# A change to a kernel

A Trainium2 kernel in Tile for eight cores. Each change is traced through the code before it is run; then its result is given, and at the end why.

## The inputs

From the reference program:

~~~python
kernel_name = 'mk_prb_d1_jaxref_r8_34d001'
_drawn_inputs = setup_float32
def setup_float32(seed: int=0):
    np.random.seed(seed)
    _w = jnp.asarray
    def _L0_attn_setup():
        import jax, jax.numpy as jnp
        import numpy as np
        B, T, D = (1, 256, 512)
        H, G = (32, 8)
        HD = D // H
        REP = H // G
        KV_DIM = 2 * HD * G
        key = jax.random.key(0)
        k0, k1, k2, k3 = jax.random.split(key, 4)
        x = jax.random.normal(k0, (B, T, D), dtype=jnp.float32)
        Wq = jax.random.normal(k1, (D, D), dtype=jnp.float32) * 0.02
        Wkv = jax.random.normal(k2, (D, KV_DIM), dtype=jnp.float32) * 0.02
        Wo = jax.random.normal(k3, (D, D), dtype=jnp.float32) * 0.02
        bo = jnp.zeros((D,), dtype=jnp.float32)
        return {'x': x, 'Wq': Wq, 'Wkv': Wkv, 'Wo': Wo, 'bo': bo}
    _L0_attn_in = _L0_attn_setup()
    def _L0_ffn_setup():
        import jax, jax.numpy as jnp
        import numpy as np
        H = 512
        I = 256
        E = 16
        TOPK = 4
        SI = 256
        key = jax.random.key(0)
        ks = jax.random.split(key, 9)
        s = 0.02
        return {'hidden_states': jax.random.normal(ks[0], (2, 256, H), dtype=jnp.float32), 'gate_w': jax.random.normal(ks[1], (E, H), dtype=jnp.float32) * s, 'bias': jnp.zeros((E,), dtype=jnp.float32), 'Wg': jax.random.normal(ks[2], (E, I, H), dtype=jnp.float32) * s, 'Wu': jax.random.normal(ks[3], (E, I, H), dtype=jnp.float32) * s, 'Wd': jax.random.normal(ks[4], (E, H, I), dtype=jnp.float32) * s, 'Sg': jax.random.normal(ks[5], (SI, H), dtype=jnp.float32) * s, 'Su': jax.random.normal(ks[6], (SI, H), dtype=jnp.float32) * s, 'Sd': jax.random.normal(ks[7], (H, SI), dtype=jnp.float32) * s}
    _L0_ffn_in = _L0_ffn_setup()
    _d = {'L0_attn_x': _L0_attn_in['x'], 'L0_attn_Wq': _L0_attn_in['Wq'], 'L0_attn_Wkv': _L0_attn_in['Wkv'], 'L0_attn_Wo': _L0_attn_in['Wo'], 'L0_attn_bo': _L0_attn_in['bo'], 'L0_ffn_gate_w': _L0_ffn_in['gate_w'], 'L0_ffn_bias': _L0_ffn_in['bias'], 'L0_ffn_Wg': _L0_ffn_in['Wg'], 'L0_ffn_Wu': _L0_ffn_in['Wu'], 'L0_ffn_Wd': _L0_ffn_in['Wd'], 'L0_ffn_Sg': _L0_ffn_in['Sg'], 'L0_ffn_Su': _L0_ffn_in['Su'], 'L0_ffn_Sd': _L0_ffn_in['Sd']}
    _x0 = _d['L0_attn_x']
    _d['L0_attn_x'] = jax.random.normal(jax.random.fold_in(jax.random.key(0), 1), (4, 256, 512), dtype=_x0.dtype)
    del _x0
    return _d
def setup_float32(seed=0):
    import zlib
    import numpy as np
    out = dict(_drawn_inputs(seed))
    spreads = {'L0_attn_bo': (0.0, 0.1), 'L0_ffn_bias': (0.0, 0.53)}
    factors = {'L0_attn_Wq': 8.0,
     'L0_ffn_gate_w': 4.329,
     'L0_ffn_Wg': 3.313,
     'L0_ffn_Wu': 3.262,
     'L0_ffn_Wd': 3.241}
    for name, (base, spread) in spreads.items():
        noise = np.random.default_rng([zlib.crc32(name.encode()), seed]).standard_normal(out[name].shape)
        drawn = base * np.exp(spread * noise) if base else spread * noise
        out[name] = jnp.asarray(drawn.astype(out[name].dtype))
    for name, factor in factors.items():
        out[name] = (out[name] * factor).astype(out[name].dtype)
    return out
def setup_inputs():
    return {k: jnp.asarray(v).astype(jnp.bfloat16) for k, v in setup_float32(0).items()}
~~~

## The kernel

This version passes the check below.

~~~python
from concourse import bass, mybir
from concourse.libnrt import PhysicalAddress, get_dma_mask_from_physical, logical_to_physical_core_id
BF = mybir.dt.bfloat16
F32 = mybir.dt.float32
ACT = mybir.ActivationFunctionType
ALU = mybir.AluOpType
AX = mybir.AxisListType
POOL = mybir.EngineType.Pool
GROUPS = [list(range(8))]
ALL8 = ("core_a", "core_b", "hbm")
FOLD_ENGINES = 8
ENGINES = {POOL, mybir.EngineType.PE, mybir.EngineType.Activation, mybir.EngineType.DVE}
def input_shard_spec():
    return {
        "L0_attn_Wq": (None, "hbm"),
        "L0_attn_Wkv": (None, ALL8),
        "L0_attn_Wo": ("hbm", None),
        "L0_ffn_Wg": (ALL8, None, None),
        "L0_ffn_Wu": (ALL8, None, None),
        "L0_ffn_Wd": (ALL8, None, None),
        "L0_ffn_Sg": (ALL8, None),
        "L0_ffn_Su": (ALL8, None),
        "L0_ffn_Sd": (None, ALL8),
    }
def core(arm, r):
    lg = arm.logical - arm.logical % 8 + r
    phys = logical_to_physical_core_id(lg, arm.node_id_4, trn_type="TRN2")
    return PhysicalAddress.from_phys(phys, node_id=arm.node_id_4)
def kernel(tc, ins, outs):
    nc = tc.nc
    pe, dve, act, pool, sp = nc.tensor, nc.vector, nc.scalar, nc.gpsimd, nc.sync
    x, Wq, Wkv, Wo, bo = (ins["L0_attn_" + n] for n in ("x", "Wq", "Wkv", "Wo", "bo"))
    gw, bias, Wg, Wu, Wd, Sg, Su, Sd = (
        ins["L0_ffn_" + n] for n in ("gate_w", "bias", "Wg", "Wu", "Wd", "Sg", "Su", "Sd"))
    out = outs[0]
    with (
        tc.sbuf_pool(name="sb", bufs=1) as sb,
        tc.sbuf_pool(name="wk", bufs=3) as wk,
        tc.psum_pool(name="ps", bufs=1) as ps,
        tc.tile_pool(name="dram", bufs=1, space=bass.MemoryType.DRAM) as dram,
    ):
        def mm():
            return ps.tile([128, 512], F32, name="mm", tag="mm", bufs=3)
        def mmT():
            return ps.tile([128, 2, 4, 128], BF, name="mm", tag="mm", bufs=3)
        def small(shape, dt):
            return ps.tile(shape, dt, name="sm", tag="sm", bufs=1)
        x2 = [sb.tile([128, 2, 512], BF, name=f"x{b}") for b in range(4)]
        sp.dma_start(out=x2[0][:, 0, :], in_=x[0, 0:128, :])
        act.dma_start(out=x2[0][:, 1, :], in_=x[0, 128:256, :])
        sp.dma_start(out=x2[1][:], in_=x[1].rearrange("(j p) h -> p j h", p=128))
        sp.dma_start(out=x2[2][:], in_=x[2].rearrange("(j p) h -> p j h", p=128))
        sp.dma_start(out=x2[3][:], in_=x[3].rearrange("(j p) h -> p j h", p=128))
        bias_bc = sb.tile([128, 16], BF, name="bias_bc")
        pid_pe = pe.partition_id()
        pid_pool = pool.partition_id()
        wT = {}
        for e in range(2):
            for n in ("g", "u"):
                wT[n, e] = sb.tile([128, 4, 256], BF, name=f"T_{n}{e}")
            wT["d", e] = sb.tile([128, 2, 512], BF, name=f"T_d{e}")
        misc = sb.tile([128, 4, 128], BF, name="misc")
        wkvg = sb.tile([128, 4, 48], BF, name="wkvg")
        wq_sb = sb.tile([128, 4, 256], BF, name="wq_sb")
        xT = sb.tile([128, 4, 1024], BF, name="xT")
        sp.dma_start_transpose(out=wT["g", 0][:], in_=Wg[0])
        sp.dma_start_transpose(out=wT["u", 0][:], in_=Wu[0])
        sp.dma_start(out=wkvg[:, :, 0:32], in_=Wkv[:, :].rearrange("(k p) c -> p k c", p=128))
        sp.dma_start_transpose(out=misc[:, :, 64:96], in_=Sg[:, :])
        sp.dma_start_transpose(out=misc[:, :, 96:128], in_=Su[:, :])
        sp.dma_start(out=wq_sb[:], in_=Wq[:, :].rearrange("(k p) c -> p k c", p=128))
        sp.dma_start_transpose(out=wT["g", 1][:], in_=Wg[1])
        sp.dma_start_transpose(out=wT["u", 1][:], in_=Wu[1])
        sp.dma_start_transpose(out=wkvg[:, :, 32:48], in_=gw[:, :])
        for b in range(4):
            sp.dma_start_transpose(out=xT[:, :, 256 * b:256 * b + 256], in_=x[b])
        sp.dma_start(out=bias_bc[:], in_=bias[:].partition_broadcast(128))
        for e in range(2):
            sp.dma_start_transpose(out=wT["d", e][:], in_=Wd[e])
        sd_nat = sb.tile([128, 4, 4, 32], BF, name="sd_nat")
        sp.dma_start(out=sd_nat[:, :, 0, :], in_=Sd[:, :].rearrange("(k p) i -> p k i", p=128))
        wo_sb = sb.tile([128, 2, 512], BF, name="wo_sb")
        sp.dma_start(out=wo_sb[:], in_=Wo[:, :].rearrange("(k p) h -> p k h", p=128))
        bo_bc = sb.tile([128, 512], BF, name="bo_bc")
        sp.dma_start(out=bo_bc[:], in_=bo[:].partition_broadcast(128))
        xo = sb.tile([128, 2, 512], BF, name="xo")
        pid_sp = sp.partition_id()
        sp.dma_start(out=xo[:], in_=x[bass.ds(pid_sp // 2, 1), :, :].rearrange("b (j p) h -> p (b j) h", p=128))
        ident = sb.tile([128, 128], BF, name="ident")
        mhalf = sb.tile([128, 2], F32, name="mhalf")
        causal = sb.tile([128, 256], BF, name="causal")
        ones = sb.tile([128, 128], BF, name="ones")
        hmask = sb.tile([128, 2], F32, name="hmask")
        selc = sb.tile([128, 2], BF, name="selc")
        nmx = [[sb.tile([128, 4, 32], BF, name=f"nmx{m}{q}") for q in range(2)] for m in range(2)]
        vaug = sb.tile([128, 8, 17], BF, name="vaug")
        warm = sb.tile([128, 1], F32, name="warm")
        dve.memset(ident[:], 0.0)
        dve.memset(causal[:], 0.0)
        dve.memset(warm[:], 0.0)
        dve.memset(ones[:], 1.0)
        fin = [sb.tile([128, 512], BF, name=f"fin{t}") for t in range(8)]
        for t in range(4):
            dve.memset(fin[t][:], 0.0)
        act.activation(warm[:], warm[:], ACT.Exp)
        pool.affine_select(out=ident[:], in_=ident[:], compare_op=ALU.not_equal, fill=1.0, base=0,
                           pattern=[[-1, 128]], channel_multiplier=1)
        pool.affine_select(out=causal[:, 128:256], in_=causal[:, 128:256], compare_op=ALU.is_ge, fill=-1e30, base=0,
                           pattern=[[-1, 128]], channel_multiplier=1)
        pool.memset(mhalf[:], -0.5)
        sel = sb.tile([128, 4], F32, name="sel")
        sel_id = sb.tile([128, 128], BF, name="sel_id")
        pool.memset(sel[:], 0.0)
        pool.memset(sel[:, bass.ds(pid_pool // 2, 1)], 1.0)
        for m in range(2):
            for q in range(2):
                pool.memset(nmx[m][q][:], 0.0)
        pool.memset(vaug[:, :, 16:17], 1.0)
        xnT = sb.tile([128, 8, 4, 128], BF, name="xnT")
        mv = sb.tile([128, 8, 2], F32, name="mv")
        rstd = sb.tile([128, 8], F32, name="rstd")
        nmr = sb.tile([128, 8], F32, name="nmr")
        xn = [sb.tile([128, 512], BF, name=f"xn{t}") for t in range(8)]
        def stats(t):
            st = wk.tile([128, 6], F32, name="st")
            dve.bn_stats(st[:], x2[t // 2][:, t % 2, :])
            dve.bn_aggr(mv[:, t, :], st[:])
        def stats_act(t):
            junk = wk.tile([128, 512], BF, name="junk")
            ex2 = wk.tile([128, 1], F32, name="ex2")
            act.activation(junk[:], x2[t // 2][:, t % 2, :], ACT.Copy, scale=1.0 / 512, accum_out=mv[:, t, 0:1])
            act.activation(junk[:], x2[t // 2][:, t % 2, :], ACT.Square, scale=512.0 ** -0.5, accum_out=ex2[:])
            return ex2
        def var_act(t, ex2):
            dve.scalar_tensor_tensor(mv[:, t, 1:2], mv[:, t, 0:1], mv[:, t, 0:1], ex2[:], ALU.mult, ALU.subtract,
                                     reverse1=True)
        def rs(b):
            R = slice(2 * b, 2 * b + 2)
            ve = wk.tile([128, 2], F32, name="ve")
            pool.tensor_scalar(ve[:], mv[:, R, 1], 1e-5, 0.0, ALU.add, ALU.add)
            pool.tensor_tensor(rstd[:, R], ve[:], mhalf[:], ALU.pow)
            pool.tensor_tensor(nmr[:, R], mv[:, R, 0], rstd[:, R], ALU.mult)
        def norm(eng, t):
            eng.tensor_scalar(xn[t][:], x2[t // 2][:, t % 2, :], rstd[:, t:t + 1], nmr[:, t:t + 1], ALU.mult, ALU.subtract)
        def tr(t, copy=act.copy):
            b = 1 + t % 3
            pt = ps.tile([128, 2, 4, 128], BF, name=f"S{b}", tag=f"S{b}", bufs=1)
            for k in range(4):
                pe.transpose(pt[:, 0, k, :], xn[t][:, k * 128:(k + 1) * 128], ident[:])
            copy(xnT[:, t], pt[:, 0])
        zT = sb.tile([128, 4, 1024], BF, name="zT")
        class GateUp:
            def __init__(self, hh, e, i):
                self.hh, self.e, self.i = hh, e, i
            def _mm(self, w, p=None, tiles=(0, 4)):
                p = mm() if p is None else p
                a, b = tiles
                for k in range(4):
                    pe.matmul(p[:, 128 * a:128 * b], wT[w, self.e][:, k, 128 * self.i:128 * self.i + 128],
                              xnT[:, 4 * self.hh + a:4 * self.hh + b, k, :], start=k == 0, stop=k == 3)
                return p
            def half(self, w, p, tiles):
                p = self._mm(w, p, tiles)
                if w == "g":
                    self.pg = p
                else:
                    self.pu = p
            def g(self):
                self.pg = self._mm("g")
            def u(self):
                self.pu = self._mm("u")
            def first(self):
                t = wk.tile([128, 512], F32, name="t")
                self.a = wk.tile([128, 512], F32, name="a")
                act.activation(t[:], self.pg[:], ACT.Tanh, scale=0.5)
                dve.scalar_tensor_tensor(self.a[:], t[:], 1.0, self.pg[:], ALU.add, ALU.mult)
                return self
            def first_act(self):
                self.t = wk.tile([128, 512], BF, name="tb")
                self.gb = wk.tile([128, 512], BF, name="gb")
                act.activation(self.t[:], self.pg[:], ACT.Tanh, scale=0.5)
                act.copy(self.gb[:], self.pg[:])
            def second_act(self):
                self.ub = wk.tile([128, 512], BF, name="ub")
                act.copy(self.ub[:], self.pu[:])
            def finish(self):
                cols = slice(512 * self.hh, 512 * self.hh + 512)
                a = wk.tile([128, 512], BF, name="ab")
                dve.scalar_tensor_tensor(a[:], self.t[:], 1.0, self.gb[:], ALU.add, ALU.mult)
                dve.tensor_tensor(zT[:, 2 * self.e + self.i, cols], a[:], self.ub[:], ALU.mult)
            def second(self):
                cols = slice(512 * self.hh, 512 * self.hh + 512)
                dve.tensor_tensor(zT[:, 2 * self.e + self.i, cols], self.a[:], self.pu[:], ALU.mult)
                return self
        cwb = sb.tile([128, 2, 1024], BF, name="cwb")
        def weigh(eng, hh, e, i):
            cols = slice(512 * hh, 512 * hh + 512)
            z = zT[:, 2 * e + i, cols]
            eng.tensor_tensor(z, z, cwb[:, e, cols], ALU.mult)
        km = sb.tile([128, 2, 2, 256], BF, name="km")
        zs = sb.tile([128, 2, 128], BF, name="zs")
        qT = sb.tile([128, 2, 256], BF, name="qT")
        def kv(hh):
            pk = mm()
            for k in range(4):
                pe.matmul(pk[:], misc[:, k, :], xnT[:, 4 * hh:4 * hh + 4, k, :], start=k == 0, stop=k == 3)
            ks = wk.tile([128, 512], BF, name="ks")
            act.copy(ks[:], pk[:])
            return ks
        def kmask(engs, hh, ks):
            for j, eng in enumerate(engs):
                eng.tensor_tensor(
                    km[64 * j:64 * j + 64, hh], ks[0:64, 256 * j:256 * j + 256].unsqueeze(1).to_broadcast([64, 2, 256]),
                    hmask[0:64].unsqueeze(2).to_broadcast([64, 2, 256]), ALU.mult)
        tsh = [sb.tile([32, 512], F32, name=f"tsh{h}") for h in range(2)]
        ush = [sb.tile([32, 512], F32, name=f"ush{h}") for h in range(2)]
        def shared_in(eng, hh, ks):
            eng.tensor_tensor(ush[hh][:], ks[96:128, :], ks[64:96, :], ALU.mult)
        def shared(hh):
            ts, us = tsh[hh], ush[hh]
            pool.tensor_scalar(ts[:], ts[:], 1.0, 0.5, ALU.add, ALU.mult)
            for i in range(4):
                c = slice(128 * i, 128 * i + 128)
                pool.tensor_tensor(zs[32 * i:32 * i + 32, hh], ts[:, c], us[:, c], ALU.mult)
        def qproj():
            pq = mm()
            for m in range(2):
                for k in range(4):
                    pe.matmul(pq[:, 256 * m:256 * m + 256], wq_sb[:, k, m * 128:(m + 1) * 128],
                              xnT[:, bass.ds(qR, 2), k, :], start=k == 0, stop=k == 3)
            act.mul(qT[:].rearrange("p m t -> p (m t)"), pq[:], 0.25)
        ctx_sb = sb.tile([128, 2, 256], BF, name="ctx_sb")
        nmT = sb.tile([128, 2, 256], BF, name="nmT")
        P = [[sb.tile([128, 8, 256 - 128 * kt], BF, name=f"P{m}{kt}") for kt in range(2)] for m in range(2)]
        def bank4():
            return [ps.tile([128, 512], F32, name=f"S{i}", tag=f"S{i}", bufs=1) for i in range(4)]
        def scores(m, qt):
            S = bank4()
            nk = 128 * (qt + 1)
            qs = slice(qt * 128, qt * 128 + 128)
            for i in range(4):
                r = slice(32 * i, 32 * i + 32)
                pe.matmul(S[i][:, 0:2 * nk], qT[r, m, qs], km[r, m, :, 0:nk], start=True, stop=True,
                          tile_position=(32 * i, 0))
            return S
        def reduce(m, qt, S, banks):
            nk = 128 * (qt + 1)
            for i in banks:
                for h in range(2):
                    masked = wk.tile([128, 256], BF, name="masked")
                    dve.tensor_tensor_reduce(masked[:, 0:nk], S[i][:, h * nk:h * nk + nk], causal[:, 256 - nk:256], 1.0,
                                             -1e30, ALU.add, ALU.max, nmx[m][qt][:, i, h:h + 1])
        def rowmax(m, qt):
            pt = small([128, 128], BF)
            pe.transpose(pt[:], nmx[m][qt][:].rearrange("p i c -> p (i c)"), ident[:])
            act.mul(nmT[:, m, qt * 128:qt * 128 + 128], pt[:], -1.0)
        def probs(m, kt):
            ST = bank4()
            nq = 256 - 128 * kt
            qs = slice(128 * kt, 256)
            for hp in range(2):
                for w in range(2):
                    for i in range(4):
                        r = slice(32 * i, 32 * i + 32)
                        o = ST[i][:, hp * nq:hp * nq + nq]
                        if w == 0:
                            pe.matmul(o, km[r, m, hp, kt * 128:kt * 128 + 128], qT[r, m, qs], start=True, stop=False,
                                      tile_position=(32 * i, 0))
                        else:
                            pe.matmul(o, selc[r, hp:hp + 1].to_broadcast([32, 128]), nmT[r, m, qs], start=False,
                                      stop=True, tile_position=(32 * i, 0))
            return ST
        def expo(m, kt, ST, banks):
            nq = 256 - 128 * kt
            p = P[m][kt]
            for i in banks:
                act.activation(p[:, 2 * i:2 * i + 2].rearrange("p h q -> p (h q)"), ST[i][:, 0:2 * nq], ACT.Exp)
        def causal_zero(m, kt, h0=0, n=8):
            p = P[m][kt][:, h0:h0 + n, 0:128]
            pool.affine_select(out=p, in_=p, compare_op=ALU.is_ge, fill=0.0, base=0,
                               pattern=[[0, n], [1, 128]], channel_multiplier=-1)
        def values(m):
            pc = mm()[:, 0:272].rearrange("p (q h d) -> p q h d", q=2, h=8)
            for qt in range(2):
                for h in range(8):
                    for kt in range(qt + 1):
                        q0 = (qt - kt) * 128
                        pe.matmul(pc[:, qt, h, :], P[m][kt][:, h, q0:q0 + 128], vaug[:, 4 * m + 2 * (h // 4) + kt, :],
                                  start=kt == 0, stop=kt == qt)
            rec = wk.tile([128, 2, 8], F32, name="rec")
            dve.reciprocal(rec[:], pc[:, :, :, 16])
            dve.tensor_tensor(ctx_sb[:, :, 128 * m:128 * m + 128].rearrange("p q (h d) -> p q h d", h=8),
                              pc[:, :, :, 0:16], rec[:].unsqueeze(3).to_broadcast([128, 2, 8, 16]), ALU.mult)
        B3 = [128, 8, 16]
        cwo = sb.tile([128, 2, 8], BF, name="cwo")
        hr = sb.tile([128, 8], F32, name="hr")
        lg = sb.tile(B3, F32, name="lg")
        sc = sb.tile(B3, F32, name="sc")
        own = sb.tile([128, 8, 2], F32, name="own")
        def router():
            pl = mm()[:, 0:288].rearrange("p (r e) -> p r e", r=9)
            for k in range(4):
                pe.matmul(pl[:, 8, :], ones[:], wkvg[:, k, 16:48], start=k == 0, stop=k == 3)
            for R in range(8):
                for k in range(4):
                    pe.matmul(pl[:, R, :], xT[:, k, 128 * R:128 * R + 128], wkvg[:, k, 16:48], start=k == 0, stop=k == 3)
            gsum = sb.tile([128, 9, 32], F32, name="gsum")
            act.copy(gsum[:], pl)
            return gsum
        def route(gsum):
            pool.tensor_scalar(hr[:], rstd[:], 0.5, 0.0, ALU.mult, ALU.add)
            pool.tensor_tensor(lg[:], gsum[:, 8:9, 16:32].to_broadcast(B3), mv[:, :, 0:1].to_broadcast(B3), ALU.mult)
            pool.tensor_tensor(lg[:], gsum[:, 0:8, 16:32], lg[:], ALU.subtract)
            pool.tensor_tensor(lg[:], lg[:], hr[:].unsqueeze(2).to_broadcast(B3), ALU.mult)
        vt = sb.tile(B3, F32, name="vt")
        def vfold(gsum):
            pool.tensor_tensor(vt[:], gsum[:, 8:9, 0:16].to_broadcast(B3), mv[:, :, 0:1].to_broadcast(B3), ALU.mult)
            pool.tensor_tensor(vt[:], gsum[:, 0:8, 0:16], vt[:], ALU.subtract)
            pool.tensor_tensor(vaug[:, :, 0:16], vt[:], rstd[:].unsqueeze(2).to_broadcast(B3), ALU.mult)
        def route_tanh():
            act.activation(sc[:], lg[:], ACT.Tanh)
        def route_own():
            pool.tensor_scalar(sc[:], sc[:], 0.5, 0.5, ALU.mult, ALU.add)
            pool.tensor_tensor(sc[:], sc[:], bias_bc[:].unsqueeze(1).to_broadcast(B3), ALU.add)
            pool.tensor_copy(own[:], sc[:, :, bass.ds(pid_pool * 2, 2)])
        def choose():
            m8 = sb.tile([128, 8, 8], F32, name="m8")
            den = sb.tile([128, 8], F32, name="den")
            keep = sb.tile([128, 8, 2], F32, name="keep")
            for R in range(8):
                dve.max(m8[:, R, :], sc[:, R, :])
            dve.tensor_tensor(keep[:], own[:], m8[:, :, 3:4].to_broadcast([128, 8, 2]), ALU.is_ge)
            dve.tensor_reduce(den[:], m8[:, :, 0:4], AX.X, ALU.add)
            pool.tensor_tensor(keep[:], keep[:], own[:], ALU.mult)
            pool.tensor_scalar(den[:], den[:], 1e-20, 2.0, ALU.add, ALU.mult)
            return keep, den
        def weights(keep, den):
            dve.reciprocal(den[:], den[:])
            dve.tensor_tensor(cwo[:].rearrange("p e r -> p r e"), keep[:], den[:].unsqueeze(2).to_broadcast([128, 8, 2]),
                              ALU.mult)
        cwT = sb.tile([16, 128], BF, name="cwT")
        cw_dram = dram.tile([16, 128], BF, name="cw_dram")
        def combine():
            pt = small([16, 128], BF)
            pe.transpose(pt[:], cwo[:].rearrange("p e r -> p (e r)"), ident[:])
            act.copy(cwT[:], pt[:])
            sp.dma_start(out=cw_dram[:], in_=cwT[:])
            sp.dma_start(out=cwb[:].rearrange("p e t -> p (e t)"), in_=cw_dram[:].rearrange("r t -> (r t)").partition_broadcast(128))
        base = sb.tile([128, 2, 512], F32, name="base")
        ctxT = sb.tile([128, 2, 2, 128], BF, name="ctxT")
        attn = [sb.tile([128, 512], BF, name=f"attn{q}") for q in range(2)]
        def ctx_transpose():
            pt = small([128, 2, 2, 128], BF)
            for qt in range(2):
                for c in range(2):
                    pe.transpose(pt[:, c, qt, :], ctx_sb[:, qt, c * 128:(c + 1) * 128], ident[:])
            act.copy(ctxT[:], pt[:])
        def oproj():
            for qt in range(2):
                po = mm()
                for c in range(2):
                    pe.matmul(po[:], ctxT[:, c, qt, :], wo_sb[:, c, :], start=c == 0, stop=c == 1)
                dve.scalar_tensor_tensor(attn[qt][:], base[:, qt, :], 0.5, po[:], ALU.mult, ALU.add)
        sdT = sb.tile([128, 512], BF, name="sdT")
        part = [sb.tile([128, 512], BF, name=f"part{t}") for t in range(8)]
        def prep_down():
            pt = small([128, 4, 128], BF)
            for k in range(4):
                pe.transpose(pt[:, k, :], sd_nat[:, k].rearrange("p r i -> p (r i)"), ident[:])
            act.copy(sdT[:].rearrange("p (k c) -> p k c", k=4), pt[:])
        def down_shared(hh, pd, tiles):
            for i in tiles:
                r = slice(32 * i, 32 * i + 32)
                pe.matmul(pd[i], zs[r, hh, :], sdT[r, :], start=True, stop=False, tile_position=(32 * i, 0))
        def down(hh, pd, i, cs):
            t = 4 * hh + i
            for c in cs:
                pe.matmul(pd[i], zT[:, c, 128 * t:128 * t + 128], wT["d", c // 2][:, c % 2, :],
                          start=False, stop=c == 3 and t != 3)
        def add_attn(hh, pd, i):
            t = 4 * hh + i
            pe.matmul(pd[i], sel_id[:], attn[t % 2][:], start=False, stop=True)
        def down_out(hh, pd, i):
            t = 4 * hh + i
            if t == 3:
                act.copy(part[t][:], pd[i])
            else:
                dve.scalar_tensor_tensor(part[t][:], attn[t % 2][:], sel[:, t // 2:t // 2 + 1], pd[i], ALU.mult, ALU.add)
        def warmup(rhs, n):
            w = ps.tile([128, 512], F32, name="S0", tag="S0", bufs=1)
            for _ in range(n):
                pe.matmul(w[:, 0:rhs.shape[1]], ident[:], rhs, start=True, stop=True)
        with tc.manual_schedule(engines=ENGINES):
            X = {(hh, e, i): GateUp(hh, e, i) for hh in range(2) for e in range(2) for i in range(2)}
            dve.tensor_reduce(hmask[:], ident[:].rearrange("p (i h d) -> p h i d", i=4, h=2), AX.XY, ALU.add)
            dve.tensor_reduce(selc[:], ident[:].rearrange("p (i c) -> p c i", i=4)[:, 0:2, :], AX.X, ALU.max)
            stats(0)
            stats(1)
            e3 = stats_act(3)
            warmup(x2[0][:, 0, :], 8)
            rs(0)
            stats(2)
            e5 = stats_act(5)
            var_act(3, e3)
            rs(1)
            norm(dve, 0)
            norm(dve, 1)
            tr(0)
            warmup(x2[0][:, 0, :], 1)
            tr(1)
            stats(4)
            var_act(5, e5)
            rs(2)
            warmup(x2[0][:, 0, :], 2)
            norm(dve, 2)
            norm(dve, 3)
            tr(2)
            tr(3)
            X[0, 0, 0].half("g", None, (0, 2))
            X[0, 0, 0].half("u", None, (0, 2))
            stats(6)
            stats(7)
            rs(3)
            norm(dve, 4)
            norm(dve, 5)
            tr(4)
            X[0, 0, 0].half("g", X[0, 0, 0].pg, (2, 4))
            tr(5)
            X[0, 0, 0].half("u", X[0, 0, 0].pu, (2, 4))
            pool.tensor_copy(misc[:, :, 0:64].rearrange("p k (r d) -> p k r d", r=4),
                             wkvg[:, :, 0:16].unsqueeze(2).to_broadcast([128, 4, 4, 16]))
            norm(dve, 6)
            norm(dve, 7)
            X[0, 0, 0].first()
            tr(6)
            tr(7)
            k0 = kv(0)
            X[0, 0, 0].second()
            kmask((dve, pool), 0, k0)
            shared_in(dve, 0, k0)
            for t in range(4, 8):
                dve.memset(fin[t][:], 0.0)
            qR = (pid_pe // 2) * 2
            qproj()
            X[0, 0, 1].g()
            S = scores(0, 0)
            X[0, 0, 1].first()
            act.activation(tsh[0][:], k0[64:96, :], ACT.Tanh, scale=0.5)
            shared(0)
            reduce(0, 0, S, range(4))
            X[0, 0, 1].u()
            k1 = kv(1)
            X[0, 0, 1].second()
            S = scores(0, 1)
            rowmax(0, 0)
            reduce(0, 1, S, range(4))
            act.copy(sd_nat[:, :, 1:4, :], sd_nat[:, :, 0:1, :].to_broadcast([128, 4, 3, 32]))
            gsum = router()
            kmask((pool, pool), 1, k1)
            X[0, 1, 0].g()
            X[0, 1, 0].first()
            route(gsum)
            X[0, 1, 0].half("u", None, (0, 3))
            rowmax(0, 1)
            X[0, 1, 0].half("u", X[0, 1, 0].pu, (3, 4))
            route_tanh()
            X[0, 1, 0].second()
            ST = probs(0, 0)
            route_own()
            expo(0, 0, ST, range(4))
            kd = choose()
            vfold(gsum)
            X[0, 1, 1].g()
            causal_zero(0, 0)
            X[0, 1, 1].u()
            weights(*kd)
            S = scores(1, 0)
            reduce(1, 0, S, range(4))
            X[0, 1, 1].first_act()
            X[0, 1, 1].second_act()
            X[1, 0, 0].g()
            combine()
            X[1, 0, 0].first_act()
            X[1, 0, 0].half("u", None, (0, 2))
            S = scores(1, 1)
            X[1, 0, 0].half("u", X[1, 0, 0].pu, (2, 4))
            rowmax(1, 0)
            X[1, 0, 0].second_act()
            reduce(1, 1, S, range(4))
            X[1, 0, 1].g()
            prep_down()
            X[1, 0, 1].first_act()
            X[1, 0, 1].u()
            pool.remote_dma_hostgen_rebase()
            pool.tensor_scalar(sel_id[:], ident[:], sel[:, 1:2], 0.0, ALU.mult, ALU.add)
            pool.tensor_tensor(base[:], xo[:], bo_bc[:].unsqueeze(1).to_broadcast([128, 2, 512]), ALU.add)
            ST = probs(0, 1)
            X[0, 1, 1].finish()
            X[1, 0, 0].finish()
            expo(0, 1, ST, range(4))
            rowmax(1, 1)
            causal_zero(0, 1, 0, 4)
            causal_zero(0, 1, 4, 4)
            X[1, 0, 1].second_act()
            X[1, 1, 0].g()
            X[1, 0, 1].finish()
            X[1, 1, 0].first()
            ST = probs(1, 0)
            weigh(dve, 0, 0, 0)
            weigh(dve, 0, 0, 1)
            expo(1, 0, ST, range(2))
            causal_zero(1, 0, 0, 4)
            expo(1, 0, ST, range(2, 4))
            causal_zero(1, 0, 4, 4)
            X[1, 1, 0].u()
            values(0)
            X[1, 1, 0].second()
            weigh(dve, 0, 1, 0)
            weigh(dve, 0, 1, 1)
            X[1, 1, 1].g()
            ST = probs(1, 1)
            expo(1, 1, ST, range(4))
            causal_zero(1, 1, 0, 4)
            causal_zero(1, 1, 4, 4)
            act.activation(tsh[1][:], k1[64:96, :], ACT.Tanh, scale=0.5)
            X[1, 1, 1].first()
            X[1, 1, 1].u()
            pd = [b[:] for b in bank4()]
            down_shared(0, pd, range(4))
            down(0, pd, 0, range(4))
            values(1)
            X[1, 1, 1].second()
            weigh(pool, 1, 0, 0)
            weigh(pool, 1, 0, 1)
            shared_in(dve, 1, k1)
            shared(1)
            down(0, pd, 1, range(4))
            ctx_transpose()
            down(0, pd, 2, range(2))
            weigh(dve, 1, 1, 0)
            weigh(dve, 1, 1, 1)
            oproj()
            down(0, pd, 2, (2, 3))
            down(0, pd, 3, range(4))
            add_attn(0, pd, 3)
            for i in range(4):
                down_out(0, pd, i)
            pd = [mm()[:] for _ in range(3)] + [ps.tile([128, 512], F32, name="S0", tag="S0", bufs=1)[:]]
            down_shared(1, pd, range(4))
            for i in range(4):
                down(1, pd, i, range(4))
                down_out(1, pd, i)
            for g, halves in enumerate(((range(0, 2), range(2, 4)), (range(4, 6), range(6, 7), range(7, 8)))):
                tiles, parts = range(4 * g, 4 * g + 4), len(halves)
                with tc.collective(
                    replica_groups=GROUPS,
                    shared_ins=[part[t][:] for t in tiles],
                    shared_outs=[fin[t][:] for t in tiles], sems=parts + 1, stream=g,
                ) as cc:
                    landed, read = cc.sems[:parts], cc.sems[parts]
                    for arm in tc.SwitchCoreId([POOL], n=512):
                        r = arm.logical % 8
                        me = core(arm, r)
                        mask = 0xFFFF
                        for s in range(8):
                            mask &= get_dma_mask_from_physical(me.phys, core(arm, s).phys)
                        assert mask.bit_count() == FOLD_ENGINES
                        rows = slice(16 * r, 16 * r + 16)
                        root = core(arm, 0)
                        for k, half in enumerate(halves):
                            pieces = []
                            for t in half:
                                S = []
                                for s in range(8):
                                    last = t == half[-1]
                                    S.append(bass.Src(part[t][rows, :], pnc=None if s == r else core(arm, s).pnc,
                                                      read_sem=read.sem if last or s != r else None,
                                                      later=not last and s != r))
                                pieces.append((S, [bass.Dst(fin[t][rows, :], rid=root.rid, pnc=root.pnc,
                                                            write_sem=landed[k].sem)]))
                            cc.remote_dma_fused([bass.RemoteDMATransfer(pieces=pieces, dma_engine_mask=mask, alu_op=1)])
                        if r == 0:
                            for k, half in enumerate(halves):
                                cc.wait_inc(landed[k], 8 * FOLD_ENGINES, acquire=[fin[t][:] for t in half])
                    cc.wait_inc(read, 8 * FOLD_ENGINES * parts, acquire_for_writing=[part[t][:] for t in tiles])
                for t in tiles:
                    (act if t % 2 else sp).dma_start(out=out[t // 2, 128 * (t % 2):128 * (t % 2) + 128, :], in_=fin[t][:])
~~~

## The check

Each version is built for the chip and then run in the instruction-level simulator with its race detector on. The run must end, and the outputs must be finite and agree with the reference within bounds. A version can fail by a data race, a semaphore race, a deadlock, NaN or inf, wrong values, a read of memory that it has not written, or a refusal by the build. The simulator fills memory that was never written with NaN and refuses most reads of bytes that still belong to an earlier tile. Tile gives a tile its slot at its first write; tiles of one tag take their slots in the order in which the code first writes them, while other ready work may be reordered; a deadlock over slots is found when the kernel is built.

## Change 1, to the kernel above

~~~diff
--- before.py
+++ after.py
@@ -119,7 +119,6 @@
         xnT = sb.tile([128, 8, 4, 128], BF, name="xnT")
         mv = sb.tile([128, 8, 2], F32, name="mv")
         rstd = sb.tile([128, 8], F32, name="rstd")
-        nmr = sb.tile([128, 8], F32, name="nmr")
         xn = [sb.tile([128, 512], BF, name=f"xn{t}") for t in range(8)]
         def stats(t):
             st = wk.tile([128, 6], F32, name="st")
@@ -136,12 +135,9 @@
                                      reverse1=True)
         def rs(b):
             R = slice(2 * b, 2 * b + 2)
-            ve = wk.tile([128, 2], F32, name="ve")
-            pool.tensor_scalar(ve[:], mv[:, R, 1], 1e-5, 0.0, ALU.add, ALU.add)
-            pool.tensor_tensor(rstd[:, R], ve[:], mhalf[:], ALU.pow)
-            pool.tensor_tensor(nmr[:, R], mv[:, R, 0], rstd[:, R], ALU.mult)
+            pool.tensor_scalar(rstd[:, R], mv[:, R, 1], 1e-5, -0.5, ALU.add, ALU.pow)
         def norm(eng, t):
-            eng.tensor_scalar(xn[t][:], x2[t // 2][:, t % 2, :], rstd[:, t:t + 1], nmr[:, t:t + 1], ALU.mult, ALU.subtract)
+            eng.tensor_scalar(xn[t][:], x2[t // 2][:, t % 2, :], mv[:, t, 0:1], rstd[:, t:t + 1], ALU.subtract, ALU.mult)
         def tr(t, copy=act.copy):
             b = 1 + t % 3
             pt = ps.tile([128, 2, 4, 128], BF, name=f"S{b}", tag=f"S{b}", bufs=1)
@@ -411,7 +407,6 @@
             stats(4)
             var_act(5, e5)
             rs(2)
-            warmup(x2[0][:, 0, :], 2)
             norm(dve, 2)
             norm(dve, 3)
             tr(2)
~~~

### Trace

1. The diff, in order.
   - Hunk 1 drops the SBUF tile `nmr` ([128, 8] fp32).
   - Hunk 2, `rs`: drops `ve` (pool `wk`, tag `ve`) and merges three Pool instructions into one `tensor_scalar` with ADD then POW, writing `rstd[:, R]` from `mv[:, R, 1]`. The tile `mhalf` loses its reader.
   - Hunk 2, `norm`: the scalars become `mv[:, t, 0:1]` and `rstd[:, t:t + 1]`, and the ops become subtract then mult.
   - Hunk 3 drops one `warmup` of two matmuls on PSUM tag `S0`.

2. Is any removed name still used? `nmr` occurs only in its definition, its write in `rs` and its read in `norm`, and all three go. `ve` was local to `rs`. `mhalf` keeps its tile and `pool.memset(mhalf[:], -0.5)`; a written tile with no reader has company in the `w` of `warmup`, whose PSUM is never read either. No undefined name remains. Space only shrinks.

3. Is the arithmetic the same? Old: x·rstd − mean·rstd. New: (x − mean)·rstd, with scalar 1 = `mv[:, t, 0:1]` (mean) under subtract and scalar 2 = `rstd` under mult. The order of scalars matches the order of ops. For `rs`, op0 gives var + 1e-5 and op1 raises to −0.5, which equals `ve ** mhalf`. The variance of unit-normal rows over 512 elements is near 1, so the base is positive and finite. The results differ only by fp32 rounding before the bf16 store into `xn`.

4. Are the operands legal? In `norm` both pointer scalars are [128, 1] fp32; the Trainium skill's Vector engine page says that two such scalars must share a dtype, and they do. All inputs start at partition 0, so the cross-quadrant hang does not arise. In `rs` the input `mv[:, R, 1]` is [128, 2] with a step of two fp32 elements, exactly what the old first instruction read, and the output `rstd[:, R]` is [128, 2] contiguous. Everything is SBUF, so Pool may touch it. POW already ran on Pool as `tensor_tensor`; as the second op of a `tensor_scalar` the operation is the same with an immediate of −0.5. The Trainium skill does not say which ALU ops Pool's `tensor_scalar` takes, so this stays an open risk with no printed line against it.

5. Who writes the new reads of `mv` in `norm`?
   - t = 0: `dve.bn_aggr(mv[:, 0, :], st[:])` in `stats(0)`, before `rs(0)` and `norm(dve, 0)`.
   - t = 3: ACT's `accum_out=mv[:, t, 0:1]` in `stats_act(3)`; DVE's `var_act(3, e3)` reads that element, then `rs(1)`, then `norm(dve, 3)`.
   - t = 5: `stats_act(5)`, `var_act(5, e5)`, `rs(2)`, `norm(dve, 5)`.
   - t = 7: `stats(7)`, `rs(3)`, `norm(dve, 7)`.
   Each producer is traced before its reader.

6. Does dropping `nmr` lose an ordering? Formerly Pool read the mean and DVE waited on Pool. Now DVE reads the mean itself. For t = 0 that is a DVE-to-DVE read-after-write, which the engine's DRAIN does not make safe; but `mv` is a Tile tile, so the dependency is tracked per access and a wait is generated where needed. In addition `norm` waits on `rstd`, and Pool's `rs` waited on `bn_aggr`, which wrote mean and variance in one instruction. For t = 3 and 5 the ACT write is ordered ahead of `var_act`. No later line rewrites `mv`; `route` and `vfold` only read it, so no write-after-read arises.

7. Is `rstd` complete before its other readers? b = 0..3 write columns 0:2, 2:4, 4:6 and 6:8; `route` reads all eight on Pool long after `rs(3)`, and `vfold` likewise. Within Pool the partitions are the same in writer and reader, so each core reads its own share.

8. Does the removed warmup leave a hole? It first-wrote a fresh `S0` tile, ran two matmuls with start=True and stop=True, and nothing read it. The earlier warmups (8 and 1) remain. The next `S0` user is `scores(0, 0)`, whose `pe.matmul(... start=True, stop=True)` clears its own bits over `S[0]`. The slot order on `S0` simply loses one entry, and each remaining tile is released by its last access, so no cycle forms. No wait of another engine hung on this warmup.

9. Does the manual order in `ENGINES` create a cycle? Pool now has one instruction per `rs` where it had three; DVE still waits on Pool after `rs(b)`, and Pool waits on earlier DVE/ACT statistics only. Nothing runs backwards.

10. Weighing: no fault was found. The riskiest new access is the DVE read of `mv[:, t, 0:1]`, closed by `dve.bn_aggr(mv[:, t, :], st[:])` or by `var_act` ahead of `rs`. The residual risk is a build refusal of POW in Pool's `tensor_scalar`. The forecast is that the version should pass.

Verdict before the run: it passes the check (chance of passing: 88 in 100).

### Result

The version was refused by the build.

~~~text
AssertionError: tensor_scalar on nc.gpsimd: op0=add and op1=pow must each be one of bypass, add, subtract, mult, max, min, is_equal, is_gt, is_ge, is_le, is_lt, the Pool engine's TENSOR_SCALAR op set (neuron-cc: NCC_IXCG966 "Instruction engine check failed (Pool)"; a bit-vector op pair is a Vector-engine-only form there, NCC_IBIR766). not_equal and the bit-vector ops run on nc.vector.tensor_scalar; divide, pow, mod and abs_max on neither engine's tensor_scalar
~~~

## Trying a fix

Steps 4 and 10 left this open: the message's op0=add and op1=pow are `ALU.add` and `ALU.pow` in the merged `rs` line, and Pool's `tensor_scalar` set lacks pow. The repair must raise by `tensor_tensor` with `mhalf`, as the passing kernel did, in place on `rstd`; no other `tensor_scalar` uses pow.

~~~diff
--- before.py
+++ after.py
@@ -136,5 +136,6 @@
         def rs(b):
             R = slice(2 * b, 2 * b + 2)
-            pool.tensor_scalar(rstd[:, R], mv[:, R, 1], 1e-5, -0.5, ALU.add, ALU.pow)
+            pool.tensor_scalar(rstd[:, R], mv[:, R, 1], 1e-5, 0.0, ALU.add, ALU.add)
+            pool.tensor_tensor(rstd[:, R], rstd[:, R], mhalf[:], ALU.pow)
         def norm(eng, t):
             eng.tensor_scalar(xn[t][:], x2[t // 2][:, t % 2, :], mv[:, t, 0:1], rstd[:, t:t + 1], ALU.subtract, ALU.mult)
~~~

Both Pool forms now occur in the passing kernel: add with add in `tensor_scalar`, pow in `tensor_tensor` against `mhalf`. The in-place power reads and writes the same [128, 2] elements, so each core stays on its own partitions, and `norm` waits for the last writer of `rstd`. `nmr`, `ve` and the warmup stay gone. The small remaining risk is a fault in the new `norm` or in the schedule that the refusal hid. Chance of passing: 93 in 100.

The patched version passed the check.

The run confirms that raising by `tensor_tensor` instead of `tensor_scalar` cures the fault; nothing was run on a chip. The patch gives up the single instruction in `rs`, which keeps two where the starting kernel had three; `nmr`, `ve` and the warmup stay gone, though no run tested those removals one by one. "The repair must raise by `tensor_tensor` with `mhalf`" is too strong: the message bars only `tensor_scalar`, and a VectorE reciprocal followed by a `Sqrt` ACTIVATE, which the Trainium skill's page "ScalarE: Activation LUTs" gives in place of `Rsqrt`, is another route, though no run tried it here.

## Why change 1 failed

The deciding rule comes from the message: the builder checks each op of a `tensor_scalar` against a set that belongs to that instruction on that engine. Moving the merged line to `dve` would have been refused too. The first call, `rs(0)`, carries the pair, so no schedule matters. Before the change these lines were protected by their form: the add stood alone in `tensor_scalar`, and the exponent came from a tile in `tensor_tensor`.

On a chip. The build refuses this version, so no program exists and nothing reaches a chip.

The trace in hindsight. Step 4 went wrong. It reached the deciding place, noted that POW "already ran on Pool as `tensor_tensor`", and then said that "as the second op of a `tensor_scalar` the operation is the same with an immediate of −0.5". That assumed that an op legal in one instruction is legal in another on the same engine. Steps 4 and 10 both named the risk, but step 10 weighed it as residual, took the DVE read of `mv` for the riskiest new access and forecast a pass, which was false.

The printed code gave a hint: the starting kernel keeps a whole tile, filled by `pool.memset(mhalf[:], -0.5)`, only as the exponent of a `tensor_tensor`, and splits the add from the power, although the `tensor_scalar` one line above has a second op field, filled with an add of 0.0. No `tensor_scalar` of the starting kernel uses `ALU.pow`. That is a hint, not the rule, which the message states.

The arithmetic of step 3 and the ordering in steps 5 to 8 carry over to the patched version, which keeps the new `norm` and its direct reads of `mv`. Step 9's count does not: Pool has two instructions per `rs` there, the second reading what the first wrote in `rstd`.

To carry over. When a change fuses two instructions into one `tensor_scalar`, check each ALU op against that instruction's own op set on that engine; `pow` passing in Pool's `tensor_tensor` does not make it legal in `tensor_scalar`.
